# Causal multi-query attention, cross-attention and routed four-expert feed-forward over two sequences

A Trainium2 kernel in raw Bass, and a series of changes to it. Each change is traced through the code, then its result is given.

The kernel takes 16 tiles of 128 tokens, eight for each of two sequences, through causal self-attention and cross-attention, and then routes the tokens to four feed-forward experts. Attention steps `(t, g, j)` use three score banks `S` and two output banks `O`, while the projections, norms and cross-attention of neighbouring tiles are placed between the steps as side stages. `plan_side` fixes one list of positions, and PE, DVE, ACT and Pool each walk it, running the step of a position and the side stages of the position `LATER` entries before it. Side jobs rotate over three PSUM banks `W`: PE fills one and `side_ready` counts it, the reader raises `act_freed` or `dve_freed`, and `freed_wait` guards the bank's next use. A finished group is copied from `O` to `oT` by `carry_off`, which raises `ot_ready` for `heads_out`; semaphores do all the ordering between engines.

## The inputs

The reference program's inputs, by name, type and shape:

~~~text
x: float32 [2, 1024, 256]
ctx_1024: float32 [2, 77, 256]
L0_attn_g1: float32 [256]
L0_attn_Wq: float32 [1024, 256]
L0_attn_Wkv: float32 [128, 256]
L0_attn_Wout: float32 [256, 1024]
L0_attn_g2: float32 [256]
L0_xattn_W_q: float32 [256, 256]
L0_xattn_b_q: float32 [256]
L0_xattn_W_k: float32 [256, 256]
L0_xattn_b_k: float32 [256]
L0_xattn_W_v: float32 [256, 256]
L0_xattn_b_v: float32 [256]
L0_xattn_W_out: float32 [256, 256]
L0_xattn_b_out: float32 [256]
L0_ffn_w_router: float32 [256, 4]
L0_ffn_w_v: float32 [4, 256, 2048]
L0_ffn_w_proj: float32 [4, 1024, 256]
~~~

## The kernel

This version passes the check below. Parts that the changes do not touch are left out, as marked.

~~~python
from contextlib import ExitStack
import concourse.bass as bass
from concourse import mybir
F32 = mybir.dt.float32
F32R = mybir.dt.float32r
I32 = mybir.dt.int32
ACT = mybir.ActivationFunctionType
ALU = mybir.AluOpType
AX = mybir.AxisListType
P = 128
BATCH, SEQ, DIM = 2, 1024, 256
TOKENS = BATCH * SEQ
TILES = TOKENS // P
TPB = SEQ // P
CH = DIM // P
HEADS, DH = 16, 64
GROUPS = 4
HPG = HEADS // GROUPS
QKV = HEADS * DH + 2 * DH
NQ = 3
QB = QKV // NQ
HPB = QB // DH
CTX, CPAD = 77, 80
XH, XD = 16, 16
HK = XH * CPAD
HKC = HK // P
SB = 4 * CPAD
EXP, HID = 4, 1024
SORTED = TOKENS // P + EXP - 1
ROW = DIM + 1
EPS = 1e-5
SIM_SCALE = 16.0
NEG = -1e30
RING = 4
KV = TPB + 2
XS = 4
WB = 3
STAGES = [
    ("xattn_out", 0, -3, 0.00), ("heads_out", 3, -1, 0.02), ("z2_turn", 0, -2, 0.04),
    ("q_turn", 0, 1, 0.06), ("q_turn", 1, 1, 0.09), ("out_turn", 0, -1, 0.12), ("out_turn", 1, -1, 0.14),
    ("x2_logits", 0, -3, 0.15), ("q_turn", 2, 1, 0.17), ("norm_x", 0, 2, 0.19),
    ("q_turn", 3, 1, 0.21), ("q_turn", 4, 1, 0.23),
    ("heads_out", 0, 0, 0.26), ("out_proj", 0, -1, 0.27), ("z_turn", 0, 2, 0.30),
    ("scores", 0, -2, 0.33), ("scores", 1, -2, 0.37), ("xa_norm", 0, -1, 0.39),
    ("scores", 2, -2, 0.41), ("scores", 3, -2, 0.45),
    ("qkv", 0, 2, 0.48), ("x1_stats", 0, -1, 0.50), ("heads_out", 1, 0, 0.51), ("qkv", 1, 2, 0.53),
    ("probs_exp", 0, -2, 0.55), ("qkv", 2, 2, 0.57), ("z2_norm", 0, -1, 0.59), ("qkv_squares", 0, 2, 0.61),
    ("probs_sum", 0, -2, 0.63), ("qkv_sums", 0, 2, 0.66), ("probs_norm", 0, -2, 0.69),
    ("heads_out", 2, 0, 0.76), ("q_norm", 0, 2, 0.80), ("probs_turn", 0, -2, 0.83),
    ("q_high", 0, 2, 0.86), ("probs_turn", 1, -2, 0.88), ("q_low", 0, 2, 0.92), ("probs_turn", 2, -2, 0.94),
]
READER = {
    "z_turn": ["act"], "qkv": ["act"] * 3, "q_turn": ["act", "dve", "act", "dve", "act"],
    "heads_out": ["dve"] * 4, "out_turn": ["act"] * 2, "out_proj": ["dve"], "z2_turn": ["act"],
    "scores": ["dve"] * 4, "probs_turn": ["act", "dve", "act"], "xattn_out": ["dve"],
}
LN = 4
AHEAD = 3
LATER = {"pe": 0, "dve": 2, "act": 3, "pool": 3}
IDLE_POSITIONS = 8
FIRST_SLOT, LAST_SLOT = -2, TILES - 1 + 3
def plan_steps():
    steps, start = [], []
    for t in range(TILES):
        for g in range(GROUPS):
            start.append(len(steps))
            steps += [(t, g, j) for j in range(t % TPB + 1)]
    start.append(len(steps))
    return steps, start
def plan_side(start, freed):
    positions, side = [], []
    counts = {e: sum(1 for q, _ in freed if q == e) for e in ("act", "dve")}
    for slot in range(FIRST_SLOT, LAST_SLOT + 1):
        if 0 <= slot < TILES:
            ks = list(range(start[GROUPS * slot], start[GROUPS * (slot + 1)]))
        else:
            ks = [None] * IDLE_POSITIONS
        here = [[] for _ in ks]
        for name, part, shift, at in sorted(STAGES, key=lambda s: s[3]):
            t = slot + shift
            if not 0 <= t < TILES:
                continue
            job = None
            if name in READER:
                e = READER[name][part]
                counts[e] += 1
                job = len(freed)
                freed.append((e, counts[e]))
            here[int(at * len(ks))].append((name, part, t, job))
        positions += ks
        side += here
    return positions, side
def build(nc, x, wqkv_t, wout_t, g1, g2, ctx_t, xwq, xwk_t, xwv_t, xwout_t, biases, xbout,
          wr_t, w_v, w_proj, out):
    steps, group_start = plan_steps()
    N_STEPS = len(steps)
    setup = [("kv", m) for m in range(4)]
    for b in range(BATCH):
        setup += [("g", b, c, n) for c in range(CH) for n in range(4)]
        setup += [("bias", b, n) for n in range(4)]
        setup += [("v", b, n) for n in range(HKC)]
    freed = []
    for s in setup:
        e = "dve" if s[0] == "kv" else "act"
        freed.append((e, 1 + sum(1 for q, _ in freed if q == e)))
    positions, side = plan_side(group_start, freed)
    group_end = {group_start[n + 1] - 1: n for n in range(len(group_start) - 1)}
    job_of = {(name, part, t): job for here in side for name, part, t, job in here}
    N_SIDE = len(freed)
    x_rows = x.rearrange("(t p) d -> p t d", p=P)
    with ExitStack() as keep:
        def sem(name):
            return keep.enter_context(nc.semaphore(name))
        def sb(ctx, name, shape, dt=F32):
            return ctx.enter_context(nc.sbuf_tensor(name, shape, dt))
# ... lines 116 to 139 left out
        G = [sb(early, f"G{b}", [P, CH, HK]) for b in range(BATCH)]
        BI = [sb(early, f"BI{b}", [P, HK], F32R) for b in range(BATCH)]
        VP = [sb(early, f"VP{b}", [P, HKC, DIM]) for b in range(BATCH)]
# ... lines 143 to 230 left out
        S = [keep.enter_context(nc.psum_tensor(f"S{n}", [P, 512], F32)) for n in range(AHEAD)]
        O = [keep.enter_context(nc.psum_tensor(f"O{n}", [P, 512], F32)) for n in range(2)]
        W = [keep.enter_context(nc.psum_tensor(f"W{n}", [P, 512], F32)) for n in range(WB)]
        HT = [W[2], S[2]]
        sorted_rows = nc.dram_tensor("sorted_rows", [SORTED * P, ROW], F32, kind="Internal").ap()
# ... lines 236 to 320 left out
        def freed_wait(eng, job):
            if job >= WB:
                who, n = freed[job - WB]
                eng.wait_ge(act_freed if who == "act" else dve_freed, n)
        def store(pool, n):
            pool.wait_ge(res_ready, n + 1)
            pool.indirect_dma_start(out=out, out_offset=bass.IndirectOffsetOnAxis(
                ap=xs[:, n % XS, DIM:ROW].bitcast(I32), axis=0), in_=res[:, n % 2, :], in_offset=None,
                bounds_check=TOKENS - 1, oob_is_err=False).then_inc(stored[n % 2], 16)
        def program(engine):
            for n in range(len(positions) + LATER[engine]):
                k = positions[n] if n < len(positions) else None
                m = n - LATER[engine]
                yield k, side[m] if m >= 0 else []
        def freed_count(name, part, t):
            return freed[job_of[name, part, t]][1]
        def job_count(name, part, t):
            return job_of[name, part, t] + 1
        @block.sync
        def _(sp):
            for b in range(BATCH):
                sp.dma_start(xall[:, b * TPB:(b + 1) * TPB, 0:DIM], x_rows[:, b * TPB:(b + 1) * TPB, :])\
                    .then_inc(x_in[b], 16)
            sp.dma_start(wk[:], xwk_t.rearrange("(c p) n -> p c n", p=P)).then_inc(wk_in, 16)
            sp.dma_start(wv[:], xwv_t.rearrange("(c p) n -> p c n", p=P)).then_inc(wk_in, 16)
            sp.dma_start(ctxs[:], ctx_t.rearrange("(c p) n -> p c n", p=P)).then_inc(wk_in, 16)
            sp.dma_start(bcol[:], biases).then_inc(wk_in, 16)
            sp.dma_start(wq2[:], xwq.rearrange("(c p) n -> p c n", p=P)).then_inc(wk_in, 16)
            sp.dma_start(wo2[:], xwout_t.rearrange("(c p) n -> p c n", p=P)).then_inc(wk_in, 16)
            sp.dma_start(wout[:], wout_t.rearrange("(c p) n -> p c n", p=P)).then_inc(wo_in, 16)
            sp.wait_ge(consts, 14)
            for n in range(SORTED):
                sp.dma_start(sorted_rows[n * P:(n + 1) * P, :], pad_row[:]).then_inc(pad_out, 16)
            sp.wait_ge(logit_ready, TILES)
            sp.wait_ge(act_done, 1)
            sp.wait_ge(pe_done, 1)
            for n in range(EXP * CH):
                e, c = n // CH, n % CH
                if n >= 2:
                    sp.wait_ge(wlo_ready, n - 1)
                sp.dma_start(raw[:, n % 2, :], w_v[e, c * P:(c + 1) * P, :]).then_inc(raw_in[n % 2], 16)
                if c == 0:
                    sp.dma_start(wps[:, e], w_proj[e].rearrange("(c p) n -> p c n", p=P)).then_inc(ffn_w, 16)
            sp.wait_ge(scattered, 16 * TILES)
            for n in range(SORTED):
                if n >= XS:
                    sp.wait_ge(stored[(n - XS) % 2], 16 * ((n - XS) // 2 + 1))
                sp.dma_start(xs[:, n % XS, :], sorted_rows[n * P:(n + 1) * P, :]).then_inc(xs_in[n % XS], 16)
        @block.gpsimd
        def _(pool):
            nc.gpsimd.memset(ident[:], 0.0).then_inc(consts, 1)
            nc.gpsimd.memset(tri[:], 1.0).then_inc(consts, 1)
            nc.gpsimd.memset(own[:], 1.0).then_inc(consts, 1)
            nc.gpsimd.memset(rowm[:], 0.0).then_inc(consts, 1)
            nc.gpsimd.memset(half[:], -0.5).then_inc(consts, 1)
# ... lines 376 to 407 left out
            def root():
                nonlocal n_root
                n_root += 1
                pool.wait_ge(ln_step, n_root)
                if n_root > LN:
                    pool.wait_ge(ln_step, n_root)
                nc.gpsimd.tensor_tensor(rs2[:, n_root % LN, :], ri2[:, n_root % LN, :], half[:, 0:1], ALU.pow).then_inc(ln_root, 1)
            for k, stages in program("pool"):
# ... lines 416 to 420 left out
                for name, part, t, job in stages:
# ... lines 422 to 427 left out
                    elif name == "q_low":
                        pool.wait_ge(qhi_ready, t + 1)
                        pool.wait_ge(qlo_ready, t + 1)
                        if t >= KV:
                            pool.wait_ge(pv_done, group_start[GROUPS * TPB * ((t - KV) // TPB + 1)])
                        vs = t % KV
                        nc.gpsimd.tensor_copy(vhi[:, vs, 0:DH], qhl[:, HEADS + 1, 0, :].bitcast(F32)).then_inc(v_ready, 1)
# ... lines 435 to 437 left out
                    elif name == "xa_norm":
# ... lines 439 to 441 left out
                        nc.gpsimd.tensor_tensor(xall[:, t, 0:DIM], xall[:, t, 0:DIM], xa[:], ALU.add)\
                            .then_inc(x1_ready, 1)
                    elif name == "x1_stats":
                        root()
                    elif name == "z2_norm":
                        pool.wait_ge(z2_ready, t + 1)
                        nc.gpsimd.tensor_tensor(xall[:, t, 0:DIM], xall[:, t, 0:DIM], boutb[:], ALU.add)\
                            .then_inc(x1b_ready, 1)
                    elif name == "probs_norm":
                        pool.wait_ge(rsm_ready, t + 1)
                        nc.gpsimd.tensor_tensor(sc[:], sc[:], rsm[:].unsqueeze(2).broadcast_to([P, XH, CPAD]),
                                                ALU.mult).then_inc(pn_ready, 1)
                    elif name == "xattn_out":
                        root()
            pool.wait_ge(pad_out, 16 * SORTED)
            pool.wait_ge(x2_ready, TILES)
            pool.wait_ge(logit_ready, TILES)
            nc.gpsimd.iota(tnum_i[:], pattern=[[1, SORTED + 1]], base=0, channel_multiplier=0).then_inc(tile_num, 1)
            pool.wait_ge(pos_ready, 1)
            for t in range(TILES):
                pool.indirect_dma_start(out=sorted_rows, out_offset=bass.IndirectOffsetOnAxis(ap=pos_i[:, t:t + 1], axis=0),
                                        in_=xall[:, t, :], in_offset=None).then_inc(scattered, 16)
            for n in range(SORTED):
                pool.wait_ge(f_step, n + 1)
                nc.gpsimd.tensor_tensor(frs[:], fri[:], half[:, 0:1], ALU.pow).then_inc(f_root, 1)
                if n >= 2:
                    store(pool, n - 2)
            store(pool, SORTED - 2)
            store(pool, SORTED - 1)
            for n in range(2):
                pool.wait_ge(stored[n], 16 * ((SORTED - n + 1) // 2))
        @block.scalar
        def _(act):
            carried = set()
            def carry_off(G_):
                if G_ in carried or (G_ == len(group_start) - 2 and False):
                    return
                carried.add(G_)
                act.wait_ge(pv_done, group_start[G_ + 1])
                if G_ >= 2:
                    act.wait_ge(rl_ready, G_ - 1)
                nc.scalar.copy(oT[0:DH + 1, G_ % 2, :], O[G_ % 2][0:DH + 1, :]).then_inc(ot_ready, 1)
            act.dma_start(wqkv[:], wqkv_t.rearrange("(c p) n -> p c n", p=P)).then_inc(w_in, 16)
            act.dma_start(g1c[:], g1).then_inc(w_in, 16)
            for job, s in enumerate(setup):
                if s[0] == "kv":
                    continue
                act.wait_ge(side_ready, job + 1)
                w = W[job % WB]
                if s[0] == "g":
                    _, b, c, n = s
                    nc.scalar.copy(G[b][:, c, n * SB:(n + 1) * SB], w[:, 0:SB]).then_inc(act_freed, 1)
                elif s[0] == "bias":
                    _, b, n = s
                    if b > 0 and n == 0:
                        act.wait_ge(bias_step, 5 * b)
                    nc.scalar.copy(braw[:, n * SB:(n + 1) * SB], w[:, 0:SB]).then_inc(act_freed, 1)
                else:
                    _, b, n = s
                    nc.scalar.copy(VP[b][:, n, :], w[:, 0:DIM]).then_inc(act_freed, 1)
            seen_last = False
            for k, stages in program("act"):
                seen_last = seen_last or k == N_STEPS - 1
                if k is not None:
                    act.wait_ge(s_ready, k + 1)
                    if k >= RING:
                        act.wait_ge(pl_ready, k - RING + 1)
                    nc.scalar.activation(pr[:, k % RING, :], S[k % AHEAD][:], ACT.Exp, scale=SIM_SCALE)\
                        .then_inc(p_ready, 1)
                    if k - AHEAD in group_end:
                        carry_off(group_end[k - AHEAD])
                for name, part, t, job in stages:
                    if name == "z_turn":
                        act.wait_ge(side_ready, job + 1)
                        if t >= 1:
                            act.wait_ge(side_ready, job_count("qkv", 2, t - 1))
                        nc.scalar.copy(zT[:].rearrange("p c n -> p (c n)"), W[job % WB][:, 0:DIM]).then_inc(act_freed, 1)
                    elif name == "qkv":
                        act.wait_ge(side_ready, job + 1)
                        if t >= 1 and part == 0:
                            act.wait_ge(qn_ready, t)
                            act.wait_ge(sq_ready, t)
                        nc.scalar.copy(qraw[:, part * QB:(part + 1) * QB], W[job % WB][:, 0:QB]).then_inc(act_freed, 1)
                    elif name == "qkv_squares":
                        act.wait_ge(act_freed, freed_count("qkv", 2, t))
                        if t >= 1:
                            act.wait_ge(ss_ready, t)
                        nc.scalar.activation(sq[:], qraw[:], ACT.Square).then_inc(sq_ready, 1)
                    elif name == "q_high":
                        act.wait_ge(qn_ready, t + 1)
                        if t >= 1:
                            act.wait_ge(side_ready, job_count("q_turn", 4, t - 1))
                            act.wait_ge(v_ready, 2 * t)
                            act.wait_ge(kdup_ready, 2 * t)
                        nc.scalar.copy(qhl[:, :, 0, :], qn[:]).then_inc(qhi_ready, 1)
                    elif name == "q_turn" and part in (0, 2):
                        act.wait_ge(side_ready, job + 1)
                        if t >= 2:
                            act.wait_ge(s_ready, group_start[GROUPS * (t - 1)])
                        nc.scalar.copy(qT[t % 2][:, 4 * part:4 * part + 4, :].rearrange("p h q -> p (h q)"),
                                       W[job % WB][:]).then_inc(act_freed, 1)
                    elif name == "q_turn" and part == 4:
                        act.wait_ge(side_ready, job + 1)
                        if t >= KV:
                            act.wait_ge(s_ready, group_start[GROUPS * TPB * ((t - KV) // TPB + 1)])
                        nc.scalar.copy(kT[:, t % KV].rearrange("p a k -> p (a k)"), W[job % WB][:, 0:2 * P])\
                            .then_inc(act_freed, 1)
                    elif name == "out_turn":
                        act.wait_ge(side_ready, job + 1)
                        if t >= 1 and part == 0:
                            act.wait_ge(side_ready, job_count("out_proj", 0, t - 1))
                        nc.scalar.copy(onT[:, 4 * part:4 * part + 4, :].rearrange("p c q -> p (c q)"), W[job % WB][:])\
                            .then_inc(act_freed, 1)
                    elif name == "z2_turn":
                        act.wait_ge(side_ready, job + 1)
                        if t >= 1:
                            act.wait_ge(side_ready, job_count("scores", 3, t - 1))
                        nc.scalar.copy(z2T[:].rearrange("p c n -> p (c n)"), W[job % WB][:, 0:DIM]).then_inc(act_freed, 1)
                    elif name == "probs_exp":
                        act.wait_ge(sc_ready, t + 1)
                        nc.scalar.activation(sc[:], sc[:], ACT.Exp).then_inc(pe_ready, 1)
                    elif name == "probs_turn" and part != 1:
                        act.wait_ge(side_ready, job + 1)
                        if t >= 1 and part == 0:
                            act.wait_ge(side_ready, job_count("xattn_out", 0, t - 1))
                        c = min(4, HKC - 4 * part)
                        nc.scalar.copy(pT[:, 4 * part:4 * part + c, :].rearrange("p c q -> p (c q)"),
                                       W[job % WB][:, 0:c * P]).then_inc(act_freed, 1)
                if k is None and seen_last:
                    for e in sorted(group_end):
                        if e > N_STEPS - 1 - AHEAD and group_end[e] not in carried:
                            carry_off(group_end[e])
            act.wait_ge(act_freed, max(n for e, n in freed if e == "act"))
            act.wait_ge(pe_ready, TILES)
            act.wait_ge(qhi_ready, TILES)
            act.sem_inc(act_done, 1)
            for n in range(EXP * CH):
                act.wait_ge(raw_in[n % 2], 16 * (n // 2 + 1))
                nc.scalar.copy(whi[:, n // CH, n % CH, :], raw[:, n % 2, :]).then_inc(whi_ready, 1)
            def rows_high(n):
                act.wait_ge(f_turn, n + 1)
                if n >= 1:
                    act.wait_ge(up_ready, 2 * n)
                nc.scalar.copy(fzh[:].rearrange("p c n -> p (c n)"), W[0][:, 0:DIM]).then_inc(fzh_ready, 1)
            def hidden_out(n):
                for c in range(2):
                    act.wait_ge(h_turned, 2 * n + c + 1)
                    if n >= 1 and c == 0:
                        act.wait_ge(down_ready, n)
                    nc.scalar.copy(hT[:, 4 * c:4 * c + 4, :].rearrange("p c q -> p (c q)"), HT[c][:]).then_inc(hT_ready, 1)
            rows_high(0)
            for n in range(SORTED):
                act.wait_ge(up_ready, 2 * n + 1)
# ... lines 595 to 604 left out
        def _(dve):
# ... lines 606 to 608 left out
            def own_step(ins):
                nonlocal n_self
                n_self += 1
                ins.then_inc(ln_self, 1)
                dve.wait_ge(ln_self, n_self)
            def root_of(src):
                nonlocal n_ln
                n_ln += 1
                n = n_ln % LN
                own_step(nc.vector.bn_stats(st2[:], src))
                own_step(nc.vector.bn_aggr(mv2[:, n, :], st2[:]))
                if n_ln > LN:
                    dve.wait_ge(ln_root, n_ln - LN)
                nc.vector.tensor_scalar(ri2[:, n, :], mv2[:, n, 1:2], EPS, None, ALU.add).then_inc(ln_step, 1)
            def normed(out_, src):
                nonlocal n_used
                n_used += 1
                dve.wait_ge(ln_root, n_used)
                return nc.vector.tensor_scalar(out_, src, mv2[:, n_used % LN, 0:1], rs2[:, n_used % LN, :],
                                               ALU.subtract, ALU.mult)
# ... lines 629 to 640 left out
            dve.wait_ge(stats_ok, 2 * TILES)
            nc.vector.tensor_scalar(rin[:], mv[:, :, 1], 1.0 + EPS, EPS * EPS, ALU.mult, ALU.add).then_inc(stats_in, 1)
            dve.wait_ge(w_in, 32)
            for c in range(CH):
                nc.vector.tensor_scalar(wqkv[:, c, :], wqkv[:, c, :], g1c[:, c:c + 1], None, ALU.mult).then_inc(wq_scaled, 1)
            dve.wait_ge(wk_in, 16 * 6)
            for m in range(CH):
                nc.vector.tensor_copy(bqb[:, m, :], bcol[:, 0, m:m + 1].broadcast_to([P, P])).then_inc(bd_ready, 1)
            for m in range(4):
                dve.wait_ge(side_ready, m + 1)
                src = W[m % WB][:, 0:BATCH * CTX].rearrange("p (b k) -> p b k", b=BATCH)
                nc.vector.tensor_scalar(kvT[:, m, :, 0:CTX], src, bcol[:, 1 + m // CH, m % CH:m % CH + 1],
                                        0.25 if m < CH else 1.0, ALU.add, ALU.mult).then_inc(dve_freed, 1)
            dve.wait_ge(dve_freed, 4)
            dve.wait_ge(own_ok, 2)
            dve.wait_ge(consts, 14)
            for b in range(BATCH):
# ... lines 658 to 670 left out
                dve.wait_ge(bias_step, 5 * b + 3)
                nc.vector.tensor_scalar(blo[:], blo[:], rowm[:, 1:2], None, ALU.mult).then_inc(bias_step, 1)
                dve.wait_ge(bias_step, 5 * b + 4)
                nc.vector.scalar_tensor_tensor(out=BI[b][:], in0=bhi[:].bitcast(F32), scalar=rowm[:, 0:1], in1=blo[:],
                                               op0=ALU.mult, op1=ALU.add).then_inc(bias_step, 1)
            nc.vector.tensor_scalar(pick[:], ones[:], rowm[:, 0:1], rowm[:, 1:2], ALU.mult, ALU.add).then_inc(bias_step, 1)
            dve.wait_ge(bias_step, 5 * BATCH + 1)
            dve.wait_ge(side_ready, len(setup))
            dve.wait_ge(act_freed, len(setup) - 4)
            nc.vector.memset(vhi[:, :, DH:DH + 2].bitcast(F32), 1.0).then_inc(dconst, 1)
            nc.vector.memset(vlo[:, :, DH:DH + 2].bitcast(F32), 0.0).then_inc(dconst, 1)
            dve.wait_ge(rstd_ok, 1)
            diag = 0
            for k, stages in program("dve"):
# ... lines 685 to 697 left out
                for name, part, t, job in stages:
                    if name == "norm_x":
                        if t >= 2:
                            dve.wait_ge(side_ready, job_count("z_turn", 0, t - 2))
                        nc.vector.tensor_scalar(z[t % 2][:], xall[:, t, 0:DIM], mv[:, t, 0:1], rstd[:, t:t + 1],
                                                ALU.subtract, ALU.mult).then_inc(z_ready, 1)
                    elif name == "qkv_sums":
# ... lines 705 to 710 left out
                        if t >= 1:
                            dve.wait_ge(rn_ready, t)
                        nc.vector.tensor_tensor(ssc[:], ss[:], floor[:], ALU.max).then_inc(ssc_ready, 1)
                    elif name == "q_norm":
                        dve.wait_ge(rn_ready, t + 1)
                        if t >= 1:
                            dve.wait_ge(qhi_ready, t)
                            dve.wait_ge(qlo_ready, t)
                        nc.vector.tensor_tensor(qn[:], qraw[:].rearrange("p (h d) -> p h d", d=DH),
                                                rn[:].unsqueeze(2).broadcast_to([P, HEADS + 2, DH]), ALU.mult)\
                            .then_inc(qn_ready, 1)
                    elif name == "q_low":
                        dve.wait_ge(qhi_ready, t + 1)
                        nc.vector.tensor_tensor(qhl[:, :, 1, :], qn[:], qhl[:, :, 0, :].bitcast(F32), ALU.subtract)\
                            .then_inc(qlo_ready, 1)
                        dve.wait_ge(qlo_ready, t + 1)
                        for n in range(2):
                            nc.vector.tensor_copy(kdup[:, n], qhl[:, HEADS, n, :].bitcast(F32).unsqueeze(1).broadcast_to([P, 2, DH]))\
                                .then_inc(kdup_ready, 1)
                    elif name == "q_turn" and part in (1, 3):
                        dve.wait_ge(side_ready, job + 1)
                        if t >= 2:
                            dve.wait_ge(s_ready, group_start[GROUPS * (t - 1)])
                        nc.vector.tensor_copy(qT[t % 2][:, 4 * part:4 * part + 4, :].rearrange("p h q -> p (h q)"),
                                              W[job % WB][:]).then_inc(dve_freed, 1)
                    elif name == "probs_turn" and part == 1:
                        dve.wait_ge(side_ready, job + 1)
                        nc.vector.tensor_copy(pT[:, 4:8, :].rearrange("p c q -> p (c q)"), W[job % WB][:]).then_inc(dve_freed, 1)
                    elif name == "heads_out":
                        dve.wait_ge(side_ready, job + 1)
                        src = W[job % WB][:, 0:HPG * (DH + 1)].rearrange("p (h d) -> p h d", d=DH + 1)
                        nc.vector.reciprocal(rl[:], src[:, :, DH]).then_inc(rl_ready, 1)
                        dve.wait_ge(rl_ready, GROUPS * t + part + 1)
                        if t >= 2 and part == 0:
                            dve.wait_ge(side_ready, job_count("out_turn", 1, t - 2))
                        nc.vector.tensor_tensor(
                            on[t % 2][:, part * DIM:(part + 1) * DIM].rearrange("p (h d) -> p h d", d=DH),
                            src[:, :, 0:DH], rl[:].unsqueeze(2).broadcast_to([P, HPG, DH]), ALU.mult)\
                            .then_inc(dve_freed, 1)
                    elif name == "out_proj":
                        dve.wait_ge(side_ready, job + 1)
                        if t >= 1:
                            dve.wait_ge(xa_ready, t)
                        nc.vector.tensor_copy(xc[:], W[job % WB][:, 0:DIM]).then_inc(dve_freed, 1)
                        dve.wait_ge(dve_freed, freed[job][1])
                        root_of(xc[:])
                    elif name == "xa_norm":
                        if t >= 1:
                            dve.wait_ge(x1_ready, t)
                        normed(xa[:], xc[:]).then_inc(xa_ready, 1)
                    elif name == "x1_stats":
                        dve.wait_ge(x1_ready, t + 1)
                        root_of(xall[:, t, 0:DIM])
                    elif name == "z2_norm":
                        if t >= 1:
                            dve.wait_ge(side_ready, job_count("z2_turn", 0, t - 1))
                        normed(z2[:], xall[:, t, 0:DIM]).then_inc(z2_ready, 1)
                    elif name == "scores":
                        dve.wait_ge(side_ready, job + 1)
                        if t >= 1 and part == 0:
                            dve.wait_ge(side_ready, job_count("probs_turn", 2, t - 1))
                        src = W[job % WB][:, 0:SB].rearrange("p (h k) -> p h k", k=CPAD)
                        nc.vector.tensor_reduce(mx[:, 4 * part:4 * part + 4], src, AX.X, ALU.max).then_inc(mx_ready, 1)
                        dve.wait_ge(mx_ready, 4 * t + part + 1)
                        nc.vector.tensor_tensor(sc[:, 4 * part:4 * part + 4, :], src,
                                                mx[:, 4 * part:4 * part + 4].unsqueeze(2).broadcast_to([P, 4, CPAD]),
                                                ALU.subtract).then_inc(dve_freed, 1)
                        if part == 3:
                            dve.wait_ge(dve_freed, freed[job][1])
                            dve.sem_inc(sc_ready, 1)
                    elif name == "probs_sum":
                        dve.wait_ge(pe_ready, t + 1)
                        nc.vector.tensor_reduce(sm[:], sc[:], AX.X, ALU.add).then_inc(sm_ready, 1)
                        dve.wait_ge(sm_ready, t + 1)
                        if t >= 1:
                            dve.wait_ge(pn_ready, t)
                        nc.vector.reciprocal(rsm[:], sm[:]).then_inc(rsm_ready, 1)
                    elif name == "xattn_out":
                        dve.wait_ge(side_ready, job + 1)
                        dve.wait_ge(x1b_ready, t + 1)
                        nc.vector.tensor_tensor(xall[:, t, 0:DIM], xall[:, t, 0:DIM], W[job % WB][:, 0:DIM], ALU.add)\
                            .then_inc(dve_freed, 1)
                        dve.wait_ge(dve_freed, freed[job][1])
                        dve.sem_inc(x2_ready, 1)
                        root_of(xall[:, t, 0:DIM])
# ... lines 796 to 804 left out
            def r(ins):
                nonlocal n_r
                n_r += 1
                ins.then_inc(route, 1)
                dve.wait_ge(route, n_r)
# ... lines 810 to 818 left out
            N_OH = n_r
# ... lines 820 to 846 left out
            def f(ins):
                nonlocal n_f
                n_f += 1
                ins.then_inc(f_self, 1)
                dve.wait_ge(f_self, n_f)
# ... lines 852 to 855 left out
            def norm_rows(n):
                src = xs[:, n % XS, 0:DIM]
                dve.wait_ge(xs_in[n % XS], 16 * (n // XS + 1))
                f(nc.vector.bn_stats(fst[:], src))
                f(nc.vector.bn_aggr(fmv[:], fst[:]))
                nc.vector.tensor_scalar(fri[:], fmv[:, 1:2], EPS, None, ALU.add).then_inc(f_step, 1)
                dve.wait_ge(f_root, n + 1)
                if n >= 1:
                    dve.wait_ge(f_turn, n)
                nc.vector.tensor_scalar(fz[:], src, fmv[:, 0:1], frs[:], ALU.subtract, ALU.mult).then_inc(fz_ready, 1)
            def rows_low(n):
                dve.wait_ge(fzh_ready, n + 1)
                nc.vector.tensor_tensor(fzl[:].rearrange("p c n -> p (c n)"), W[0][:, 0:DIM],
                                        fzh[:].rearrange("p c n -> p (c n)").bitcast(F32), ALU.subtract)\
                    .then_inc(fzT_ready, 1)
            def add_rows(n):
                dve.wait_ge(down_ready, n + 1)
                if n >= 2:
                    dve.wait_ge(stored[n % 2], 16 * (n // 2))
                nc.vector.tensor_tensor(res[:, n % 2, :], xs[:, n % XS, 0:DIM], W[1][:, 0:DIM], ALU.add)\
                    .then_inc(res_ready, 1)
# ... lines 877 to 892 left out
        def _(pe):
# ... lines 894 to 925 left out
            def scores_of(k):
                t, g, j = steps[k]
                if k >= AHEAD:
                    pe.wait_ge(p_ready, k - AHEAD + 1)
                if g == 0 and j == 0:
                    pe.wait_ge(act_freed, freed_count("q_turn", 4, t))
                    pe.wait_ge(dve_freed, freed_count("q_turn", 3, t))
                ks = (t - t % TPB + j) % KV
                q = qT[t % 2][:, HPG * g:HPG * (g + 1), :].rearrange("p h q -> p (h q)")
                nc.tensor.matmul(S[k % AHEAD][:], kT[:, ks, 0, :], q, start=True, stop=False)
                nc.tensor.matmul(S[k % AHEAD][:], kT[:, ks, 1, :], q, start=False, stop=True).then_inc(s_ready, 1)
            def values_of(k):
                t, g, j = steps[k]
                G_ = GROUPS * t + g
                o = O[G_ % 2][0:DH + 1, :]
                if j == 0:
                    if G_ >= 2:
                        pe.wait_ge(ot_ready, G_ - 1)
                    if g == 0:
                        pe.wait_ge(v_ready, 2 * (t + 1))
# ... lines 946 to 950 left out
                pe.wait_ge(pl_ready, k + 1)
                nc.tensor.matmul(o, vhi[:, vs, 0:DH + 1], pl[:, k % RING, :], start=False, stop=last).then_inc(pv_done, 1)
            for k, stages in program("pe"):
                if k == 0:
# ... lines 955 to 960 left out
                for name, part, t, job in stages:
# ... lines 962 to 968 left out
                    elif name == "qkv":
                        pe.wait_ge(act_freed, freed_count("z_turn", 0, t))
                        freed_wait(pe, job)
                        for c in range(CH):
# ... lines 973 to 984 left out
                    elif name == "heads_out":
                        pe.wait_ge(ot_ready, GROUPS * t + part + 1)
                        freed_wait(pe, job)
                        for h in range(HPG):
# ... lines 989 to 992 left out
                    elif name == "out_turn":
                        pe.wait_ge(dve_freed, freed_count("heads_out", 3, t))
                        freed_wait(pe, job)
                        for c in range(4):
# ... lines 997 to 999 left out
                    elif name == "out_proj":
                        pe.wait_ge(act_freed, freed_count("out_turn", 1, t))
                        freed_wait(pe, job)
                        for c in range(8):
# ... lines 1004 to 1011 left out
                    elif name == "scores":
                        pe.wait_ge(act_freed, freed_count("z2_turn", 0, t))
                        freed_wait(pe, job)
                        w = W[job % WB][:, 0:SB]
# ... lines 1016 to 1028 left out
                    elif name == "xattn_out":
                        pe.wait_ge(act_freed, freed_count("probs_turn", 2, t))
                        pe.wait_ge(dve_freed, freed_count("probs_turn", 1, t))
                        freed_wait(pe, job)
                        for c in range(HKC):
# ... lines 1034 to 1044 left out
            def turn_rows(n):
                pe.wait_ge(fz_ready, n + 1)
                if n >= 1:
                    pe.wait_ge(fzT_ready, n)
                for c in range(CH):
                    mm = nc.tensor.transpose(W[0][:, c * P:(c + 1) * P], fz[:, c * P:(c + 1) * P], ident[:])
                mm.then_inc(f_turn, 1)
            def up(n):
# ... lines 1053 to 1056 left out
                for part, banks in ((0, S[0:2]), (1, O)):
                    for q in range(2):
                        if n >= 1:
                            pe.wait_ge(gate_ready if part == 0 else h_ready, 2 * (n - 1) + q + 1)
                        for m, (rows, w, c) in enumerate(passes):
                            at = expert * (CH * 2 * HID) + (c * 2 * HID + part * HID + q * 512)
# ... lines 1063 to 1066 left out
            def turn_hidden(n):
                pe.wait_ge(h_ready, 2 * n + 2)
                for q in range(2):
                    if n >= 1:
                        pe.wait_ge(hT_ready, 2 * (n - 1) + q + 1)
                    for c in range(4):
                        mm = nc.tensor.transpose(HT[q][:, c * P:(c + 1) * P],
                                                 gate[:, n % 2, (4 * q + c) * P:(4 * q + c + 1) * P], ident[:])
                    mm.then_inc(h_turned, 1)
            def down(n, expert):
                if n >= 1:
                    pe.wait_ge(res_ready, n)
                flat = wps[:].rearrange("p e c n -> p (e c n)")
                for c in range(HID // P):
                    if c % 4 == 0:
                        pe.wait_ge(hT_ready, 2 * n + c // 4 + 1)
                    at = expert * (HID // P * DIM) + c * DIM
                    mm = nc.tensor.matmul(W[1][:, 0:DIM], hT[:, c, :], flat[:, bass.ds(at, DIM)],
                                          start=c == 0, stop=c == HID // P - 1)
                mm.then_inc(down_ready, 1)
# ... lines 1087 to 1098 left out
ONEHOT_STEPS = 10
ROUTE_STEPS = 46
def kernel(**inputs):
# ... lines 1102 to 1125 left out
    for name, a in arrays.items():
        a = np.ascontiguousarray(a)
        feed[f"in_{name}"] = a
        args[name] = nc.dram_tensor(f"in_{name}", a.shape, mybir.dt.from_np(a.dtype), kind="ExternalInput").ap()
    out = nc.dram_tensor("out_0", (TOKENS, DIM), F32, kind="ExternalOutput").ap()
# ... lines 1131 to 1134 left out
~~~

## The check

Each version is built for the chip and then run in the instruction-level simulator with its race detector on. The run must end, and the outputs must be finite and agree with the reference within bounds. A version can fail by a data race (a PSUM bank conflict among them), a semaphore race, a deadlock, NaN or inf, wrong values, a read of memory that it has not written, or a refusal by the build. The simulator fills memory that was never written with NaN and refuses most reads of bytes that still belong to an earlier tile.

## Change 1, to the kernel above

~~~diff
--- before.py
+++ after.py
@@ -58,6 +58,7 @@
 AHEAD = 3
 LATER = {"pe": 0, "dve": 2, "act": 3, "pool": 3}
 IDLE_POSITIONS = 8
+MIN_POSITIONS = 4
 FIRST_SLOT, LAST_SLOT = -2, TILES - 1 + 3
 def plan_steps():
     steps, start = [], []
@@ -72,7 +73,10 @@
     counts = {e: sum(1 for q, _ in freed if q == e) for e in ("act", "dve")}
     for slot in range(FIRST_SLOT, LAST_SLOT + 1):
         if 0 <= slot < TILES:
-            ks = list(range(start[GROUPS * slot], start[GROUPS * (slot + 1)]))
+            own = range(start[GROUPS * slot], start[GROUPS * (slot + 1)])
+            ks = []
+            for n, k in enumerate(own):
+                ks += [k] + [None] * (max(len(own), MIN_POSITIONS) * (n + 1) // len(own) - len(ks) - 1)
         else:
             ks = [None] * IDLE_POSITIONS
         here = [[] for _ in ks]
@@ -472,11 +476,7 @@
                 pool.wait_ge(stored[n], 16 * ((SORTED - n + 1) // 2))
         @block.scalar
         def _(act):
-            carried = set()
             def carry_off(G_):
-                if G_ in carried or (G_ == len(group_start) - 2 and False):
-                    return
-                carried.add(G_)
                 act.wait_ge(pv_done, group_start[G_ + 1])
                 if G_ >= 2:
                     act.wait_ge(rl_ready, G_ - 1)
@@ -499,17 +499,15 @@
                 else:
                     _, b, n = s
                     nc.scalar.copy(VP[b][:, n, :], w[:, 0:DIM]).then_inc(act_freed, 1)
-            seen_last = False
-            for k, stages in program("act"):
-                seen_last = seen_last or k == N_STEPS - 1
+            for n, (k, stages) in enumerate(program("act")):
                 if k is not None:
                     act.wait_ge(s_ready, k + 1)
                     if k >= RING:
                         act.wait_ge(pl_ready, k - RING + 1)
                     nc.scalar.activation(pr[:, k % RING, :], S[k % AHEAD][:], ACT.Exp, scale=SIM_SCALE)\
                         .then_inc(p_ready, 1)
-                    if k - AHEAD in group_end:
-                        carry_off(group_end[k - AHEAD])
+                if 0 <= n - AHEAD < len(positions) and positions[n - AHEAD] in group_end:
+                    carry_off(group_end[positions[n - AHEAD]])
                 for name, part, t, job in stages:
                     if name == "z_turn":
                         act.wait_ge(side_ready, job + 1)
@@ -567,10 +565,6 @@
                         c = min(4, HKC - 4 * part)
                         nc.scalar.copy(pT[:, 4 * part:4 * part + c, :].rearrange("p c q -> p (c q)"),
                                        W[job % WB][:, 0:c * P]).then_inc(act_freed, 1)
-                if k is None and seen_last:
-                    for e in sorted(group_end):
-                        if e > N_STEPS - 1 - AHEAD and group_end[e] not in carried:
-                            carry_off(group_end[e])
             act.wait_ge(act_freed, max(n for e, n in freed if e == "act"))
             act.wait_ge(pe_ready, TILES)
             act.wait_ge(qhi_ready, TILES)
@@ -739,6 +733,8 @@
                     elif name == "heads_out":
                         dve.wait_ge(side_ready, job + 1)
                         src = W[job % WB][:, 0:HPG * (DH + 1)].rearrange("p (h d) -> p h d", d=DH + 1)
+                        if part > 0 or t > 0:
+                            dve.wait_ge(dve_freed, freed_count("heads_out", (part - 1) % GROUPS, t if part else t - 1))
                         nc.vector.reciprocal(rl[:], src[:, :, DH]).then_inc(rl_ready, 1)
                         dve.wait_ge(rl_ready, GROUPS * t + part + 1)
                         if t >= 2 and part == 0:
~~~

Position padding to a minimum of 4 is added, `carry_off` is triggered three positions after a group's end, and `heads_out` waits for its predecessor's `dve_freed`. Two things are to be checked: whether every group, the last included, is carried off exactly once and before a scalar wait depending on its `ot_ready`, and whether the new `dve_freed` count always belongs to an earlier vector instruction.

Every tile has at least four steps, so `max(len(own), MIN_POSITIONS)` is `len(own)` and no `None` enters a tile. ACT walks `len(positions) + 3` entries, so `n - AHEAD` visits each position once; the 64 group ends are distinct steps, and `None` is no key of `group_end`. The last group has 24 idle positions behind it and is met too. A group ending at position p is carried off at entry p + 3, ahead of the stages of position p. With m steps per group, `heads_out` part 0 falls at `int(0.26 * 4 * m)`, at least m, against an end at m - 1. Parts 1 and 2 clear theirs likewise, and part 3 falls in the next slot. Scalar waits behind it come at p + 4 or later.

`plan_side` numbers `dve_freed` counts in the order in which the vector engine runs its jobs. The predecessor is part - 1, or part 3 of tile t - 1, which at 0.02 of slot t precedes part 0 at 0.26. Its multiply is therefore an earlier instruction of the same stream, and the wait cannot hold itself up.

Verdict: it passes the check.

Result: the version passed the check.

## Change 2, on top of change 1

~~~diff
--- before.py
+++ after.py
@@ -75,8 +75,10 @@
         if 0 <= slot < TILES:
             own = range(start[GROUPS * slot], start[GROUPS * (slot + 1)])
             ks = []
-            for n, k in enumerate(own):
-                ks += [k] + [None] * (max(len(own), MIN_POSITIONS) * (n + 1) // len(own) - len(ks) - 1)
+            most = len(own) - AHEAD
+            for n, k in enumerate(own[:most]):
+                ks += [k] + [None] * (max(most, MIN_POSITIONS - AHEAD) * (n + 1) // most - len(ks) - 1)
+            ks += own[most:]
         else:
             ks = [None] * IDLE_POSITIONS
         here = [[] for _ in ks]
@@ -733,8 +735,6 @@
                     elif name == "heads_out":
                         dve.wait_ge(side_ready, job + 1)
                         src = W[job % WB][:, 0:HPG * (DH + 1)].rearrange("p (h d) -> p h d", d=DH + 1)
-                        if part > 0 or t > 0:
-                            dve.wait_ge(dve_freed, freed_count("heads_out", (part - 1) % GROUPS, t if part else t - 1))
                         nc.vector.reciprocal(rl[:], src[:, :, DH]).then_inc(rl_ready, 1)
                         dve.wait_ge(rl_ready, GROUPS * t + part + 1)
                         if t >= 2 and part == 0:
~~~

Padding is confined to the steps before a tile's last three, which stay adjacent, and the `dve_freed` wait ahead of the `rl` write is removed. Two things are to be checked: whether the new layout lists every step of each tile once and in order, and whether the remaining waits order each `reciprocal` into `rl` after the previous `heads_out` multiply has read it.

Tiles hold 4 to 32 steps, so `most = len(own) - AHEAD` is 1 to 29, while `MIN_POSITIONS - AHEAD` is 1. The `max` is therefore `most`, and each pass adds `[k]` and (n + 1) - n - 1 = 0 entries of `None`. `ks += own[most:]` appends the last three. The two slices cut one range, so each step is listed once, in order, at the positions of the version it starts from.

A `heads_out` multiply reads `rl` and raises `dve_freed`; the next `reciprocal` follows `dve.wait_ge(side_ready, job + 1)`. PE reaches part 0's job through `out_turn`, which waits for part 3's count. Part 1 has at least `z_turn` and `qkv`, or `out_proj` and `scores`, in front of it, and part 2 has two `qkv` jobs, so a `freed_wait` on `job - WB` covers the multiply. Without `qkv`, in slots 14 and 15, DVE waits for its own `sm_ready`. Part 3 follows `xattn_out`'s wait on `probs_turn`, or DVE's own `qlo_ready` wait for tiles 0 and 1. VectorE's queue is strict FIFO by the Trainium skill's "PSUM — Partial Sum Buffer", so the read is over.

Verdict: it passes the check.

Result: the version passed the check.

## Change 3, to the kernel above

~~~diff
--- before.py
+++ after.py
@@ -58,6 +58,7 @@
 AHEAD = 3
 LATER = {"pe": 0, "dve": 2, "act": 3, "pool": 3}
 IDLE_POSITIONS = 8
+MIN_POSITIONS = 8
 FIRST_SLOT, LAST_SLOT = -2, TILES - 1 + 3
 def plan_steps():
     steps, start = [], []
@@ -72,7 +73,10 @@
     counts = {e: sum(1 for q, _ in freed if q == e) for e in ("act", "dve")}
     for slot in range(FIRST_SLOT, LAST_SLOT + 1):
         if 0 <= slot < TILES:
-            ks = list(range(start[GROUPS * slot], start[GROUPS * (slot + 1)]))
+            own = range(start[GROUPS * slot], start[GROUPS * (slot + 1)])
+            ks = []
+            for n, k in enumerate(own):
+                ks += [k] + [None] * (max(len(own), MIN_POSITIONS) * (n + 1) // len(own) - len(ks) - 1)
         else:
             ks = [None] * IDLE_POSITIONS
         here = [[] for _ in ks]
~~~

Tiles with fewer than 8 steps are spread over 8 positions with idle ones between, and `carry_off` still follows step numbers. Two things are to be checked: whether `carry_off` for a four-step tile's first group precedes the scalar `z_turn` wait on `side_ready` behind that group's `heads_out`, and whether the `q_turn` copies awaited by `scores_of` can finish without that same `scores_of`.

A tile with one step per group has four steps, which the formula places at positions 0, 2, 4 and 6 of 8. `heads_out` part 0 and `z_turn` both fall at position 2, since `int(0.26 * 8)` and `int(0.30 * 8)` are 2, and the sort by `at` queues `heads_out` first. ACT runs the stages of a position three entries later, so it meets `z_turn` at entry 5. `carry_off(group_end[k - AHEAD])` for group 0 needs `k` = 3, which is entry 6.

At entry 5 ACT therefore waits for `side_ready` to count the `z_turn` job. PE has that job behind `heads_out`, where it waits for `ot_ready` to reach `GROUPS * t + part + 1` = 1. The copy that raises `ot_ready` is in `carry_off`, one entry beyond ACT's wait.

Tile 1's `q_turn` parts fall at positions 0, 0, 1, 1 and 1, ahead of `heads_out`. At `t` = 1 their copies wait on `side_ready` alone, so they need no `scores_of` of tile 1 and that place holds. ACT needs PE's `z_turn`, PE needs ACT's `carry_off`, and both stop.

Verdict: it deadlocks.

Result: the version deadlocked.

~~~text
DeadlockException: Deadlock detected!
simulate(): machine quiescent with 12 timeline(s) still parked — deadlock:
  Core 0: PE waits for ACT, ACT waits for PE.
  Core 0: PE is stuck at I-6977 (EventSemaphore, just before kernel.py:993): ot_ready (Sem136) is 0 and must be >= 1. ACT I-1003 (TensorCopy, kernel.py:487) would add 1, but comes 3 instructions after I-998, where ACT is stuck; 63 more instructions would add to it.
  Core 0: ACT is stuck at I-998 (EventSemaphore, just before kernel.py:522): side_ready (Sem110) is 66 and must be >= 68. PE I-6981 (Matmult, kernel.py:993) would add 1, but comes 4 instructions after I-6977, where PE is stuck; 381 more instructions would add to it.
[cut]
~~~

## Change 4, on top of change 1

~~~diff
--- before.py
+++ after.py
@@ -476,7 +476,11 @@
                 pool.wait_ge(stored[n], 16 * ((SORTED - n + 1) // 2))
         @block.scalar
         def _(act):
+            carried = set()
             def carry_off(G_):
+                if G_ in carried or (G_ == len(group_start) - 2 and False):
+                    return
+                carried.add(G_)
                 act.wait_ge(pv_done, group_start[G_ + 1])
                 if G_ >= 2:
                     act.wait_ge(rl_ready, G_ - 1)
@@ -733,8 +737,6 @@
                     elif name == "heads_out":
                         dve.wait_ge(side_ready, job + 1)
                         src = W[job % WB][:, 0:HPG * (DH + 1)].rearrange("p (h d) -> p h d", d=DH + 1)
-                        if part > 0 or t > 0:
-                            dve.wait_ge(dve_freed, freed_count("heads_out", (part - 1) % GROUPS, t if part else t - 1))
                         nc.vector.reciprocal(rl[:], src[:, :, DH]).then_inc(rl_ready, 1)
                         dve.wait_ge(rl_ready, GROUPS * t + part + 1)
                         if t >= 2 and part == 0:
~~~

A `carried` set that skips repeated calls is put back into `carry_off`, and the `dve_freed` wait before `heads_out` writes `rl` is removed. Two things are to be checked: whether the remaining waits order each `reciprocal` into `rl` after the previous `heads_out` multiply has read it, and whether `carried` lets every group through once, so that `ot_ready` reaches each awaited count.

One `rl` serves all 64 `heads_out` parts. A multiply reads it and raises `dve_freed`, and the next `reciprocal` sits behind `side_ready` for its own job. PE's waits ahead of that job carry the order: `out_turn` asks for part 3's count before part 0; `freed_wait` three jobs on covers part 0 before part 1, and part 1 before part 2 while two `qkv` jobs separate them; `xattn_out` asks for the later `probs_turn` count before part 3. In slots 14 and 15 DVE instead waits for its own `sm_ready`, and for tiles 0 and 1 for its own `qlo_ready`. The Trainium skill's "PSUM — Partial Sum Buffer" gives VectorE a strict FIFO queue, so the multiply in front has finished.

`group_end` has 64 keys, each a different step listed once in `positions`, and `n - AHEAD` visits every position once. `G_ in carried` is thus false at each call, and `(G_ == len(group_start) - 2 and False)` is always false. The 64 increments meet the largest `heads_out` request, `GROUPS * 15 + 3 + 1` = 64; `values_of` asks for 62 at most.

Verdict: it passes the check.

Result: the version passed the check.

## Change 5, to the kernel above

~~~diff
--- before.py
+++ after.py
@@ -58,6 +58,7 @@
 AHEAD = 3
 LATER = {"pe": 0, "dve": 2, "act": 3, "pool": 3}
 IDLE_POSITIONS = 8
+MIN_POSITIONS = 12
 FIRST_SLOT, LAST_SLOT = -2, TILES - 1 + 3
 def plan_steps():
     steps, start = [], []
@@ -72,7 +73,10 @@
     counts = {e: sum(1 for q, _ in freed if q == e) for e in ("act", "dve")}
     for slot in range(FIRST_SLOT, LAST_SLOT + 1):
         if 0 <= slot < TILES:
-            ks = list(range(start[GROUPS * slot], start[GROUPS * (slot + 1)]))
+            own = range(start[GROUPS * slot], start[GROUPS * (slot + 1)])
+            ks = []
+            for n, k in enumerate(own):
+                ks += [k] + [None] * (max(len(own), MIN_POSITIONS) * (n + 1) // len(own) - len(ks) - 1)
         else:
             ks = [None] * IDLE_POSITIONS
         here = [[] for _ in ks]
~~~

Tiles with fewer than 12 steps are spread over 12 positions with idle ones between, and `carry_off` keeps its step-number trigger. Two things are to be checked: whether the scalar engine reaches `carry_off` for each group before any `side_ready` wait on a job behind that group's `heads_out`, and whether `values_of` gets each `ot_ready` it awaits without itself holding up that `carry_off`.

Tile 0 has one step in each of four groups, and over 12 positions they stand at 0, 3, 6 and 9. Position 3 also receives `heads_out` part 0, from `int(0.26 * 12)`, and behind it `z_turn`, from `int(0.30 * 12)`. ACT handles the stages of position 3 at entry 6, after the exponential of step 2. The trigger `if k - AHEAD in group_end:` carries off group 0 at step 3, entry 9.

At entry 6 ACT blocks in `act.wait_ge(side_ready, job + 1)` for `z_turn`. PE cannot issue that job before it passes `heads_out`, whose wait asks `ot_ready` for 1, and nothing raises it before the copy at entry 9.

`values_of` asks for `ot_ready` only when `G_ >= 2`, at `G_ - 1`. `carry_off` for group 0 asks `pv_done` for `group_start[1]` = 1, which step 0 raises, and its group has no `ot_ready` wait. `values_of` therefore does not hold that call up; the `z_turn` wait does. ACT waits for a job that PE keeps behind `heads_out`, PE waits for a copy that ACT keeps behind `z_turn`, and the circle is closed.

Verdict: it deadlocks.

Result: the version deadlocked.

~~~text
DeadlockException: Deadlock detected!
simulate(): machine quiescent with 14 timeline(s) still parked — deadlock:
  Core 0: PE waits for ACT, ACT waits for PE.
  Core 0: PE is stuck at I-6977 (EventSemaphore, just before kernel.py:993): ot_ready (Sem136) is 0 and must be >= 1. ACT I-1007 (TensorCopy, kernel.py:487) would add 1, but comes 5 instructions after I-998, where ACT is stuck; 63 more instructions would add to it.
  Core 0: ACT is stuck at I-998 (EventSemaphore, just before kernel.py:522): side_ready (Sem110) is 66 and must be >= 68. PE I-6981 (Matmult, kernel.py:993
~~~
